# A change to a kernel

A Trainium2 kernel in raw Bass. Each change is traced through the code before it is run; then its result is given, and at the end why.

## The inputs

From the reference program:

~~~python
kernel_name = 'mk_xattn_ffn_d2_seqx_r4_553c8e'
~~~

The reference program's inputs, by name, type and shape:

~~~text
x: float32 [4, 512, 512]
ctx_2048: float32 [4, 512, 512]
mask_Bx1xS2_ff0: float32 [4, 1, 512]
L0_ffn_gate_w: float32 [64, 512]
L0_ffn_w_gate: float32 [64, 512, 352]
L0_ffn_w_up: float32 [64, 512, 352]
L0_ffn_w_down: float32 [64, 352, 512]
L0_ffn_sw_gate: float32 [512, 704]
L0_ffn_sw_up: float32 [512, 704]
L0_ffn_sw_down: float32 [704, 512]
L1_xattn_Wh: float32 [4, 128, 128]
L1_xattn_wg_w: float32 [512, 512]
L1_xattn_wo_w: float32 [512, 512]
L1_xattn_gn_gamma: float32 [512]
L1_xattn_gn_beta: float32 [512]
L1_ffn_router_w: float32 [16, 512]
L1_ffn_e_bias: float32 [16]
L1_ffn_gate_up_proj: float32 [16, 384, 512]
L1_ffn_down_proj: float32 [16, 512, 192]
L1_ffn_shared_gate_w: float32 [192, 512]
L1_ffn_shared_up_w: float32 [192, 512]
L1_ffn_shared_down_w: float32 [512, 192]
~~~

## The kernel

This version passes the check below. Parts that the changes do not touch are left out, as marked.

~~~python
import numpy as np
import concourse.bass as bass
from concourse import mybir
from contextlib import ExitStack
F32 = mybir.dt.float32
BF16 = mybir.dt.bfloat16
I32 = mybir.dt.int32
U32 = mybir.dt.uint32
ALU = mybir.AluOpType
ACT = mybir.ActivationFunctionType
AX = mybir.AxisListType
P = 128
B = 4
S = 512
D = 512
T = B * S
NT = T // P
KC = D // P
TB = S // P
LN_EPS = 1e-5
# ... lines 21 to 25 left out
E0, K0, I0, CAP = 64, 6, 352, 64
E1, K1, I1 = 16, 4, 192
IS0, IS1 = 2 * I0, I1
NH, HD = 4, 128
N_TILES0 = E0 * CAP // P
N_TILES1 = T * K1 // P + E1
# ... lines 32 to 38 stand in the diff
def chunks(width):
    return [(c, min(P, width - c)) for c in range(0, width, P)]
class Chain:
    def __init__(self, eng, sem):
        self.eng, self.sem, self.n = eng, sem, 0
    def __call__(self, ins):
        ins.then_inc(self.sem, 1)
        self.n += 1
        self.eng.wait_ge(self.sem, self.n)
class Program:
    def __init__(self, nc, dram, ctx):
        self.nc, self.dram, self.ctx, self.sems = nc, dram, ctx, []
        self.bank = [ctx.enter_context(nc.psum_tensor(f"bank{i}", [P, 512], F32)) for i in range(8)]
        self.x = self.sb(ctx, "x_res", [P, NT, D])
        self.xnT = None
        self.const = self.sb(ctx, "const", [P, C_ALL])
        self.up = self.sb(ctx, "up", [P, P], BF16)
        self.ones = self.sb(ctx, "ones", [P, P], BF16)
        self.tile_expert = self.sb(ctx, "tile_expert", [P, N_TILES1], I32)
        self.ident = self.const[:, C_ID:C_ID + P]
    def sb(self, ctx, name, shape, dt=F32):
        return ctx.enter_context(self.nc.sbuf_tensor(name, shape, dt))
    def hold_xnT(self, ctx, name):
        self.xnT = self.sb(ctx, name, [P, KC, T])
    def sem(self, name):
        self.sems.append(self.nc.alloc_semaphore(name=name))
        return self.sems[-1]
# ... lines 66 to 69 left out
def rsqrt_steps(nc, link, out, var, sd, tmp):
    link(nc.vector.reciprocal(out, sd))
    link(nc.vector.tensor_tensor(tmp, out, out, ALU.mult))
    link(nc.vector.tensor_tensor(tmp, tmp, var, ALU.mult))
    link(nc.vector.tensor_scalar(tmp, tmp, -0.5, 1.5, ALU.mult, ALU.add))
    link(nc.vector.tensor_tensor(out, out, tmp, ALU.mult))
def cross_attention(pg):
    nc, x, bank = pg.nc, pg.x, pg.bank
    with ExitStack() as ctx:
        def sb(name, shape, dt=F32):
            return pg.sb(ctx, "xa_" + name, shape, dt)
        c = sb("context", [P, NT, S])
        xh = sb("normed", [P, NT, D])
        mask = sb("mask", [P, B, S])
# ... lines 84 to 89 left out
        stats = sb("stats", [P, NT, 6])
        mv = sb("mv", [P, NT, 2])
        var = sb("var", [P, NT])
        sd = sb("sd", [P, NT])
        rs = sb("rs", [P, NT])
        tmp = sb("tmp", [P, NT])
# ... lines 96 to 106 left out
        var_ready = pg.sem("xa_var_ready")
        sd_ready = pg.sem("xa_sd_ready")
        normed = pg.sem("xa_normed")
# ... lines 110 to 113 left out
        turned = pg.sem("xa_turned")
        copied = pg.sem("xa_copied")
# ... lines 116 to 123 left out
        with nc.Block() as block:
# ... lines 125 to 234 left out
            def _(pe):
                def turn(n):
# ... lines 237 to 243 left out
                    last.then_inc(turned, 1)
                def multiply(n):
                    pe.wait_ge(copied, n + 1)
# ... lines 247 to 252 left out
                for n in range(NT):
                    if n % TB == 0 and n:
                        multiply(n - 1)
                    turn(n)
# ... lines 257 to 263 stand in the diff
        stats = pg.sb(ctx, name + "_stats", [P, NT, 6])
        mv = pg.sb(ctx, name + "_mv", [P, NT, 2])
        var = pg.sb(ctx, name + "_var", [P, NT])
        sd = pg.sb(ctx, name + "_sd", [P, NT])
        rs = pg.sb(ctx, name + "_rs", [P, NT])
        tmp = pg.sb(ctx, name + "_tmp", [P, NT])
        dve = pg.sem(name + "_dve")
        var_ready = pg.sem(name + "_var_ready")
        sd_ready = pg.sem(name + "_sd_ready")
        normed = pg.sem(name + "_normed")
# ... lines 274 to 280 stand in the diff
                link = Chain(v, dve)
                for n in range(NT):
                    last = nc.vector.bn_stats(stats[:, n, :], x[:, n, :])
                link(last)
                for n in range(NT):
                    last = nc.vector.bn_aggr(mv[:, n, :], stats[:, n, :])
                link(last)
                link(nc.vector.tensor_scalar(var[:], mv[:, :, 1], LN_EPS, None, ALU.add))
                nc.vector.tensor_copy(tmp[:], var[:]).then_inc(var_ready, 1)
                v.wait_ge(sd_ready, 1)
                rsqrt_steps(nc, link, rs[:], var[:], sd[:], tmp[:])
                for n in range(NT):
                    if n >= 4:
                        v.wait_ge(turned, n - 3)
# ... lines 295 to 299 left out
            def _(act):
                act.wait_ge(var_ready, 1)
                nc.scalar.activation(sd[:], var[:], ACT.Sqrt).then_inc(sd_ready, 1)
                for n in range(NT):
                    act.wait_ge(turned, n + 1)
                    nc.scalar.copy(pg.xnT[:, :, n * P:(n + 1) * P],
                                   bank[n % 4][:].rearrange("p (k t) -> p k t", k=KC)).then_inc(copied, 1)
            @block.tensor
            def _(pe):
                for n in range(NT):
                    pe.wait_ge(normed, n + 1)
                    if n >= 4:
                        pe.wait_ge(copied, n - 3)
                    for k in range(KC):
                        last = nc.tensor.transpose(bank[n % 4][:, k * P:(k + 1) * P], xh[:, n % 4, k * P:(k + 1) * P],
                                                   pg.ident)
                    last.then_inc(turned, 1)
            if rows is not None:
                @block.sync
                def _(sp):
# ... lines 320 to 334 stand in the diff
    parts = chunks(W)
    NP = len(parts)
    name = f"r{layer}_"
    groups = T // 512
    slot_list = dram[f"list{layer}"]
    n_slots = (N_TILES0 if first else N_TILES1) * P
    with ExitStack() as ctx:
        def sb(n, shape, dt=F32):
            return pg.sb(ctx, name + n, shape, dt)
        router = sb("router", [P, KC, E])
        if not first:
            gate_up = sb("gate_up", [P, KC, 2 * W])
            down = sb("down", [P, NP, D])
            silu = sb("silu", [P, 2, 512])
            hT = sb("hT", [P, NP, 512])
        bias = sb("bias", [P, E])
        logits = sb("logits", [P, NT, E])
        value = sb("value", [P, NT, E])
        top = sb("top", [P, NT, 8])
        top_at = sb("top_at", [P, NT, 8], U32)
        at = sb("at", [P, NT, 8])
        chosen = sb("chosen", [P, NT, K, E], BF16)
        work = sb("work", [P, 4, K, E])
        mask = sb("mask", [P, NT, E], BF16)
        before = sb("before", [P, NT + 1, E], BF16)
        pos = sb("pos", [P, NT, E])
        slot = sb("slot", [P, NT, K])
        kept = sb("kept", [P, NT, K])
        total = sb("total", [P, NT])
# ... lines 364 to 366 left out
        after = sb("after", [P, N_TILES1, E]) if not first else None
        tok = sb("tok", [P, NT, 1], I32)
        slots = sb("slots", [P, NT, K], I32)
# ... lines 370 to 372 left out
        router_in = pg.sem(name + "router_in")
# ... lines 374 to 378 left out
        logits_copied = pg.sem(name + "logits_copied")
        sig_ready = pg.sem(name + "sig_ready")
        shifted = pg.sem(name + "shifted")
        exp_ready = pg.sem(name + "exp_ready")
        masks_ready = pg.sem(name + "masks_ready")
        pos_ready = pg.sem(name + "pos_ready")
        slots_ready = pg.sem(name + "slots_ready")
        gated = pg.sem(name + "gated")
        silued = pg.sem(name + "silued")
        multiplied = pg.sem(name + "multiplied")
        downed = pg.sem(name + "downed")
        summed = pg.sem(name + "summed")
        now_ready = pg.sem(name + "now_ready")
        waited = pg.sem(name + "waited")
        x_stored = pg.sem(name + "x_stored")
        scattered = [pg.sem(f"{name}scattered{i}") for i in range(2)]
        with nc.Block() as block:
# ... lines 396 to 619 left out
            def _(pool):
# ... lines 621 to 639 left out
                pool.wait_ge(scattered[0], 16 * K * NT // 2)
                pool.wait_ge(scattered[1], 16 * K * NT // 2)
class Experts0:
    def __init__(self, pg, ctx):
        self.nc, self.dram = pg.nc, pg.dram
        self.full, self.rest = I0 // P, I0 % P
        self.gate_up = pg.sb(ctx, "e0_gate_up", [P, 2, 2, KC, 2 * I0])
        self.down = pg.sb(ctx, "e0_down", [P, 2, 2, self.full, D])
        self.down_rest = pg.sb(ctx, "e0_down_rest", [self.rest, 2, 2, D])
        self.gu_in = [[pg.sem(f"e0_gu_in{i}_{e}") for e in range(2)] for i in range(2)]
        self.down_in = [pg.sem(f"e0_down_in{i}") for i in range(2)]
    def load_gate_up(self, sp, j, i, e):
        sp.dma_start(self.gate_up[:, i, e], self.dram["gate_up0"][j, :, e]).then_inc(self.gu_in[i][e], 16)
# ... lines 653 to 670 stand in the diff
        entries = sb("entries", [P, N, 2], I32)
        second = sb("second", [M, N, 2], I32)
        ids = [sb(f"ids{i}", [P, 1], I32) for i in range(2)]
        targets = [sb(f"targets{i}", [M, 2], I32) for i in range(2)]
        rows = [sb(f"rows{i}", [P, D]) for i in range(2)]
        xT = sb("xT", [P, KC, P])
        silu = sb("silu", [P, W])
# ... lines 678 to 688 stand in the diff
        rows_in = [pg.sem(f"e0_rows_in{i}") for i in range(2)]
        cleared = pg.sem("e0_cleared")
        added = [pg.sem(f"e0_added{e}") for e in range(2)]
# ... lines 692 to 694 left out
        gated = pg.sem("e0_gated")
        silued = pg.sem("e0_silued")
        h_ready = pg.sem("e0_h_ready")
        h_turned = pg.sem("e0_h_turned")
        hT_ready = pg.sem("e0_hT_ready")
# ... lines 700 to 712 stand in the diff
                def load_gate_up(j, i):
                    sp.wait_ge(gated, j - 1)
                    sp.wait_ge(gu_in[1 - i][1], (j - 2 + i) * 8 + 16)
                    weights.load_gate_up(sp, j, i, 0)
                    sp.wait_ge(down_in[i], (j - 2 - i) * 16 + 32)
                    weights.load_gate_up(sp, j, i, 1)
                def load_down(j, i):
                    sp.wait_ge(downed, j - 1)
                    if not (isinstance(j, int) and j == N - 1):
                        sp.wait_ge(gu_in[1 - i][0], (j + i) * 8 + 16)
                    weights.load_down(sp, j, i)
# ... lines 724 to 751 stand in the diff
                def gather(j, i):
                    if not (isinstance(j, int) and j < 2):
                        pool.wait_ge(rows_in[i], (j - i) * 8)
                    nc.gpsimd.tensor_copy(ids[i][:], entries[:, j, 0:1]).then_inc(ids_ready, 1)
# ... lines 756 to 758 left out
                    pool.sem_inc(waited, 1)
                    nc.gpsimd.indirect_dma_start(
                        out=rows[i][:], out_offset=None, in_=dram["rows"],
                        in_offset=bass.IndirectOffsetOnAxis(ap=ids[i][:, 0:1], axis=0),
                        bounds_check=T - 1, oob_is_err=False).then_inc(rows_in[i], 16)
# ... lines 764 to 800 left out
            def _(pe):
# ... lines 802 to 806 left out
                def gate(j, i):
# ... lines 808 to 818 left out
                    last.then_inc(gated, 1)
# ... lines 820 to 824 left out
                def go_down(j, i):
# ... lines 826 to 828 left out
                    for c, (o, w) in enumerate(parts):
                        for e in range(2):
                            r = slice(e * M, (e + 1) * M)
                            rhs = down[:, i, e, c, :] if c < full else down_rest[:, i, e, :]
# ... lines 833 to 881 stand in the diff
                    act.wait_ge(row_turned, j + 1)
                    nc.scalar.copy(xT[:], bank[2][:].rearrange("p (k t) -> p k t", k=KC)).then_inc(xT_ready, 1)
# ... lines 884 to 894 stand in the diff
                    nc.scalar.activation(y[i][:], bank[4][:], ACT.Copy,
                                         scale=entries[:, j, 1:2].bitcast(F32)).then_inc(y_ready, 1)
                def unit(u, last_unit=False):
# ... lines 898 to 916 stand in the diff
                    v.wait_ge(silued, j + 1)
                    nc.vector.tensor_tensor(h[:], silu[:], bank[1][:, 0:W], ALU.mult).then_inc(h_ready, 1)
                def copy_hT(j):
                    v.wait_ge(h_turned, j + 1)
# ... lines 921 to 952 stand in the diff
    piece = W // 2
    parts = [(0, piece), (piece, piece)]
    NP = len(parts)
    name = "e1_"
    with ExitStack() as ctx:
        def sb(n, shape, dt=F32):
            return pg.sb(ctx, name + n, shape, dt)
        gate_up = sb("gate_up", [P, 2, KC, 2 * W])
        down = sb("down", [piece, 2, NP, D])
        entries = sb("entries", [P, n_tiles, 2], I32)
        ids = [sb(f"ids{i}", [P, 1], I32) for i in range(2)]
        targets = [sb(f"targets{i}", [P, 1], I32) for i in range(2)]
        rows = [sb(f"rows{i}", [P, D]) for i in range(2)]
        xT = sb("xT", [P, 2, KC, P])
        silu = sb("silu", [P, 2, W])
        h = sb("h", [P, 2, W])
        hT = sb("hT", [P, NP, P])
# ... lines 970 to 981 left out
        gated = pg.sem(name + "gated")
        silued = pg.sem(name + "silued")
# ... lines 984 to 986 left out
        downed = pg.sem(name + "downed")
        y_ready = pg.sem(name + "y_ready")
        waited = pg.sem(name + "waited")
# ... lines 990 to 1006 left out
                def load_down(j, i, again):
                    w = expert(j)
                    if again:
                        sp.wait_ge(downed, done(j) - 2)
                        hold()
                    sp.dma_start(down[:, i], dram["down1"][w]).then_inc(down_in[i], 16)
# ... lines 1013 to 1177 left out
        summed = pg.sem("routed_summed")
        with nc.Block() as block:
            @block.sync
            def _(sp):
                for b in range(B):
                    for e in range(2):
                        sp.dma_start(y[e][:, TB * b:TB * b + TB, :], pg.dram[f"total0_{e}"][b * S:(b + 1) * S, :].rearrange(
                            "(n p) d -> p n d", p=P)).then_inc(fetched[b], 16)
            @block.vector
            def _(v):
                for b in range(B):
                    four = slice(TB * b, TB * b + TB)
                    v.wait_ge(fetched[b], 32)
                    nc.vector.tensor_tensor(x[:, four, :], x[:, four, :], y[0][:, four, :], ALU.add).then_inc(summed, 1)
                    v.wait_ge(summed, b + 1)
                    nc.vector.tensor_tensor(x[:, four, :], x[:, four, :], y[1][:, four, :], ALU.add)
def retention(pg):
    nc, x, xnT, bank, dram = pg.nc, pg.x, pg.xnT, pg.bank, pg.dram
# ... lines 1196 to 1202 left out
    nc, xnT, bank, dram = pg.nc, pg.xnT, pg.bank, pg.dram
    def sb(n, shape, dt=F32):
        return pg.sb(ctx, "rt_" + n, shape, dt)
# ... lines 1206 to 1224 left out
        def _(sp):
            def load(h, i, again):
                if again:
                    sp.wait_ge(projected, (h - 1) * 12)
                    sp.wait_ge(weighed, (h - 1) * TB)
                sp.dma_start(wh[i][:], dram["wh"][h]).then_inc(head_in[i], 16)
                sp.dma_start(cT[i][:], dram["contextT"][h]).then_inc(head_in[i], 16)
                sp.dma_start(decay[i][:], dram["decay"][h]).then_inc(head_in[i], 16)
            load(0, 0, False)
            load(1, 1, False)
            for h in range(2, NH):
                load(h, h % 2, True)
        @block.gpsimd
        def _(pool):
            nc.gpsimd.memset(aT[:], 1.0).then_inc(ones_ready, 1)
# ... lines 1240 to 1309 left out
    nc, x, xnT, bank, dram = pg.nc, pg.x, pg.xnT, pg.bank, pg.dram
    def sb(n, shape, dt=F32):
        return pg.sb(ctx, "ro_" + n, shape, dt)
# ... lines 1313 to 1318 left out
    stats = sb("stats", [P, NT, 6])
    mv = sb("mv", [P, NT, 2])
    var = sb("var", [P, NT])
    sd = sb("sd", [P, NT])
    rs = sb("rs", [P, NT])
    tmp = sb("tmp", [P, NT])
    wg_in, wo_in, gb_in = pg.sem("ro_wg_in"), pg.sem("ro_wo_in"), pg.sem("ro_gb_in")
    dve = pg.sem("ro_dve")
    var_ready, sd_ready = pg.sem("ro_var_ready"), pg.sem("ro_sd_ready")
    centred = pg.sem("ro_centred")
    scaled = pg.sem("ro_scaled")
    normed = pg.sem("ro_normed")
    gated = pg.sem("ro_gated")
    wy_ready = pg.sem("ro_wy_ready")
    turned = pg.sem("ro_turned")
    copied = pg.sem("ro_copied")
# ... lines 1335 to 1338 left out
        def _(sp):
            sp.dma_start(wg[:], dram["wg"]).then_inc(wg_in, 16)
            sp.dma_start(gamma[:], dram["gamma"]).then_inc(gb_in, 16)
            sp.dma_start(beta[:], dram["beta"]).then_inc(gb_in, 16)
            sp.dma_start(wo[:], dram["wo"]).then_inc(wo_in, 16)
        @block.gpsimd
        def _(pool):
            pool.wait_ge(gb_in, 32)
            for n in range(NT):
                pool.wait_ge(centred, n + 1)
                nc.gpsimd.tensor_tensor(o[:, n, :], o[:, n, :], gamma[:], ALU.mult).then_inc(scaled, 1)
                pool.wait_ge(scaled, n + 1)
                nc.gpsimd.tensor_tensor(o[:, n, :], o[:, n, :], beta[:], ALU.add).then_inc(normed, 1)
# ... lines 1352 to 1423 left out
def copy_rows(pg, rows, out):
    nc = pg.nc
    done = pg.sem("out_done")
    with nc.Block() as block:
        @block.sync
        def _(sp):
            for b in range(B):
                sp.dma_start(out[b * S:(b + 1) * S, :], rows[b * S:(b + 1) * S, :]).then_inc(done, 16)
            sp.wait_ge(done, 16 * B)
def store_x(pg, out):
    nc = pg.nc
    done = pg.sem("out_done")
    with nc.Block() as block:
        @block.sync
        def _(sp):
            for n in range(NT):
                sp.dma_start(out[n * P:(n + 1) * P, :], pg.x[:, n, :]).then_inc(done, 16)
            sp.wait_ge(done, 16 * NT)
STAGES = 4
def build(nc, dram, out):
    with ExitStack() as ctx:
        pg = Program(nc, dram, ctx)
# ... lines 1446 to 1457 stand in the diff
            with ExitStack() as scope:
                pg.hold_xnT(scope, "xnT1")
                layernorm(pg, "ln1")
# ... lines 1461 to 1467 stand in the diff
        else:
            store_x(pg, out)
def decay_table():
    gamma = (1.0 - 2.0 ** (-5.0 - np.arange(NH, dtype=np.float32))).astype(np.float32)
    at = np.arange(S, dtype=np.float32)
    expo = at[None, :] - at[:, None]
# ... lines 1474 to 1487 left out
def kernel(**inputs):
# ... lines 1489 to 1522 left out
    dram, sent = {}, {}
    for name, v in arrays.items():
        v = np.ascontiguousarray(v)
        sent[f"in_{name}"] = v
        dram[name] = nc.dram_tensor(f"in_{name}", v.shape, mybir.dt.from_np(v.dtype), kind="ExternalInput").ap()
    dram["rows"] = nc.dram_tensor("rows", (T, D), F32).ap()
    dram["turned_rows"] = nc.dram_tensor("turned_rows", (UNITS, P, KC, UNIT), F32).ap()
    for layer, tiles in ((0, N_TILES0), (1, N_TILES1)):
        dram[f"list{layer}"] = nc.dram_tensor(f"list{layer}", (tiles * P, 2), I32).ap()
    for e in range(2):
        dram[f"total0_{e}"] = nc.dram_tensor(f"total0_{e}", (T + P, D), F32).ap()
    dram["total1"] = nc.dram_tensor("total1", (T + P, D), F32).ap()
# ... lines 1535 to 1538 left out
~~~

## The check

Each version is built for the chip and then run in the instruction-level simulator with its race detector on. The run must end, and the outputs must be finite and agree with the reference within bounds. A version can fail by a data race, a semaphore race, a deadlock, NaN or inf, wrong values, a read of memory that it has not written, or a refusal by the build. The simulator fills memory that was never written with NaN and refuses most reads of bytes that still belong to an earlier tile. The race detector takes semaphore waits and drains, with what follows from them, as order. Queue order serves between TensorE's matmuls and transposes, except in the row-tile case below; on another engine it does not order a compute instruction's write after an earlier compute instruction's read, whatever the distance. It also counts as data races, when nothing orders them, two engines on one PSUM bank and 32-partition quadrant, reads included; two matmuls from different row tiles of one tiling mode into one bank and quadrant; and two Pool instructions in which different Q7 cores both read or both write the same 16 partitions, the cores being counted from each operand's start partition. A wait on an engine's compute instruction covers its earlier compute instructions. Most reads of SBUF or PSUM bytes last written under another tensor's name are refused, padding included.

## Change 1, to the kernel above

~~~diff
--- before.py
+++ after.py
@@ -32,7 +32,8 @@
 AHEAD = 2
 UNIT = 2 * P
 UNITS = T // UNIT
-STEP = N_TILES0 // UNITS
+UNITS0 = UNITS // 2
+STEP = N_TILES0 // (UNITS - UNITS0)
 SKIPPED = 1 << 20
 C_ID, C_UP, C_IOTA, C_TOK, C_START = 0, 128, 256, 320, 336
 C_ALL = C_START + N_TILES1
@@ -257,7 +258,7 @@
                     if n % TB:
                         multiply(n - 1)
                 multiply(NT - 1)
-def layernorm(pg, name, rows=None, turned_rows=None):
+def layernorm(pg, name, rows=None):
     nc, x, bank = pg.nc, pg.x, pg.bank
     with ExitStack() as ctx:
         xh = pg.sb(ctx, name + "_normed", [P, 4, D])
@@ -274,7 +275,6 @@
         turned = pg.sem(name + "_turned")
         copied = pg.sem(name + "_copied")
         stored = [pg.sem(f"{name}_stored{i}") for i in range(4)]
-        unit_stored = pg.sem(name + "_unit_stored")
         with nc.Block() as block:
             @block.vector
             def _(v):
@@ -320,15 +320,340 @@
                     for n in range(NT):
                         sp.wait_ge(normed, n + 1)
                         sp.dma_start(rows[n * P:(n + 1) * P, :], xh[:, n % 4, :]).then_inc(stored[n % 4], 16)
-                        if turned_rows is not None and n % 2:
-                            sp.wait_ge(copied, n + 1)
-                            sp.dma_start(turned_rows[n // 2],
-                                         pg.xnT[:, :, (n - 1) * P:(n + 1) * P]).then_inc(unit_stored, 16)
                     for i in range(4):
                         sp.wait_ge(stored[i], 16 * (NT // 4))
-                    if turned_rows is not None:
-                        sp.wait_ge(unit_stored, 16 * (NT // 2))
-def route(pg, layer, out=None, preload=None):
+class Shared0:
+    def __init__(self, pg, ctx):
+        self.pg, self.nc, self.parts = pg, pg.nc, chunks(IS0)
+        self.n = len(self.parts)
+        self.gate_up = pg.sb(ctx, "s0_gate_up", [P, KC, 2 * IS0])
+        self.down = pg.sb(ctx, "s0_down", [P, self.n, D])
+        self.silu = pg.sb(ctx, "s0_silu", [P, 2, UNIT])
+        self.hT = pg.sb(ctx, "s0_hT", [P, self.n, UNIT])
+        self.weights_in = pg.sem("s0_weights_in")
+        self.gated = pg.sem("s0_gated")
+        self.silued = pg.sem("s0_silued")
+        self.multiplied = pg.sem("s0_multiplied")
+        self.downed = pg.sem("s0_downed")
+        self.summed = pg.sem("s0_summed")
+        self.waited = pg.sem("s0_waited")
+    def load(self, sp):
+        sp.dma_start(self.gate_up[:], self.pg.dram["shared_gate_up0"]).then_inc(self.weights_in, 16)
+        for c, (o, w) in enumerate(self.parts):
+            sp.dma_start(self.down[0:w, c, :], self.pg.dram["shared_down0"][o:o + w, :]).then_inc(self.weights_in, 16)
+    def tensor(self, pe, u, piece, xT, xT_in, arrived):
+        nc, bank, n = self.nc, self.pg.bank, self.n
+        if piece < n:
+            c, (o, w) = piece, self.parts[piece]
+            if c == 0:
+                pe.wait_ge(xT_in, arrived)
+            elif c == 1:
+                pe.wait_ge(self.summed, 2 * u + 1)
+            else:
+                pe.wait_ge(self.multiplied, u * n + c - 1)
+            if w < P:
+                pe.sem_inc(self.waited, 1)
+            for half in range(2):
+                for k in range(KC):
+                    last = nc.tensor.matmul(bank[5 + c % 2][0:w, half * UNIT:(half + 1) * UNIT],
+                                            self.gate_up[:, k, half * IS0 + o:half * IS0 + o + w], xT[:, k, :],
+                                            start=(k == 0), stop=(k == KC - 1))
+            last.then_inc(self.gated, 1)
+        else:
+            t = piece - n
+            if t == 0:
+                pe.wait_ge(self.multiplied, u * n + n)
+            for c, (o, w) in enumerate(self.parts):
+                last = nc.tensor.matmul(bank[7 - t][:], self.hT[0:w, c, t * P:(t + 1) * P], self.down[0:w, c, :],
+                                        start=(c == 0), stop=(c == n - 1))
+            last.then_inc(self.downed, 1)
+    def scalar(self, act, u, piece):
+        if piece < self.n:
+            w = self.parts[piece][1]
+            act.wait_ge(self.gated, u * self.n + piece + 1)
+            self.nc.scalar.activation(self.silu[0:w, piece % 2, :], self.pg.bank[5 + piece % 2][0:w, 0:UNIT],
+                                      ACT.Silu).then_inc(self.silued, 1)
+    def vector(self, v, u, piece):
+        nc, bank, x = self.nc, self.pg.bank, self.pg.x
+        if piece < self.n:
+            w = self.parts[piece][1]
+            v.wait_ge(self.silued, u * self.n + piece + 1)
+            if piece == 0:
+                v.wait_ge(self.downed, 2 * u + 1)
+            nc.vector.tensor_tensor(self.hT[0:w, piece, :], self.silu[0:w, piece % 2, :],
+                                    bank[5 + piece % 2][0:w, UNIT:2 * UNIT], ALU.mult).then_inc(self.multiplied, 1)
+        else:
+            t = piece - self.n
+            v.wait_ge(self.downed, 2 * u + t + 2)
+            nc.vector.tensor_tensor(x[:, 2 * u + t, :], x[:, 2 * u + t, :], bank[7 - t][:],
+                                    ALU.add).then_inc(self.summed, 1)
+def route0(pg, experts, shared):
+    nc, x, bank, dram = pg.nc, pg.x, pg.bank, pg.dram
+    E, K = E0, K0
+    KEPT = UNITS0 * UNIT // P
+    with ExitStack() as ctx:
+        def sb(n, shape, dt=F32):
+            return pg.sb(ctx, "r0_" + n, shape, dt)
+        xnT = sb("xnT", [P, KC, (KEPT + TB) * P])
+        xh = sb("normed", [P, TB, D])
+        router = sb("router", [P, KC, E])
+        stats = sb("stats", [P, TB, 6])
+        mv = sb("mv", [P, NT, 2])
+        var = sb("var", [P, NT])
+        sd = sb("sd", [P, NT])
+        rs = sb("rs", [P, NT])
+        tmp = sb("tmp", [P, NT])
+        logits = sb("logits", [P, 2, TB, E])
+        value = sb("value", [P, TB, E])
+        top = sb("top", [P, TB, 8])
+        top_at = sb("top_at", [P, TB, 8], U32)
+        top_i = sb("top_i", [P, TB, K], I32)
+        at = sb("at", [P, TB, 8])
+        high = sb("high", [P, TB, K])
+        chosen = sb("chosen", [P, TB, K, E], BF16)
+        work = sb("work", [P, TB, K, E], BF16)
+        count = sb("count", [P, TB, E])
+        mask = sb("mask", [P, TB, E], BF16)
+        before = sb("before", [P, TB + 1, E], BF16)
+        place = sb("place", [P, TB, E], BF16)
+        slot = sb("slot", [P, TB, K])
+        kept = sb("kept", [P, TB, K])
+        total = sb("total", [P, TB])
+        slots = sb("slots", [P, NT, K], I32)
+        entries = sb("entries", [P, NT, K, 2], I32)
+        router_in = pg.sem("r0_router_in")
+        dve = pg.sem("r0_dve")
+        var_ready, sd_ready = pg.sem("r0_var_ready"), pg.sem("r0_sd_ready")
+        normed = pg.sem("r0_normed")
+        row_stored = [pg.sem(f"r0_row_stored{i}") for i in range(TB)]
+        unit_stored = pg.sem("r0_unit_stored")
+        turned, copied = pg.sem("r0_turned"), pg.sem("r0_copied")
+        routed = pg.sem("r0_routed")
+        logits_copied = pg.sem("r0_logits_copied")
+        masks_ready = pg.sem("r0_masks_ready")
+        placed = pg.sem("r0_placed")
+        shifted, exp_ready = pg.sem("r0_shifted"), pg.sem("r0_exp_ready")
+        slots_ready = pg.sem("r0_slots_ready")
+        scattered = pg.sem("r0_scattered")
+        def column(n):
+            return n * P if n < KEPT else (KEPT + n % TB) * P
+        def half(b):
+            return slice(b % 2 * TB * E, (b % 2 + 1) * TB * E)
+        with nc.Block() as block:
+            @block.sync
+            def _(sp):
+                sp.dma_start(router[:], dram["router0"]).then_inc(router_in, 16)
+                shared.load(sp)
+                for b in range(B):
+                    for n in range(TB * b, TB * b + TB):
+                        sp.wait_ge(normed, n + 1)
+                        sp.dma_start(dram["rows"][n * P:(n + 1) * P, :], xh[:, n % TB, :]).then_inc(row_stored[n % TB], 16)
+                    for n in range(TB * b, TB * b + TB, 2):
+                        if n >= KEPT:
+                            sp.wait_ge(copied, n + 2)
+                            sp.dma_start(dram["turned_rows"][n // 2], xnT[:, :, column(n):column(n) + UNIT]
+                                         ).then_inc(unit_stored, 16)
+                    if b < 2:
+                        experts.preload(sp, b)
+                for i in range(TB):
+                    sp.wait_ge(row_stored[i], 16 * B)
+                sp.wait_ge(unit_stored, 16 * (NT - KEPT) // 2)
+            @block.gpsimd
+            def _(pool):
+                for n in range(NT):
+                    if n % TB == 0:
+                        pool.wait_ge(slots_ready, n // TB + 1)
+                    for k in range(K):
+                        nc.gpsimd.indirect_dma_start(
+                            out=dram["list0"], out_offset=bass.IndirectOffsetOnAxis(ap=slots[:, n, k:k + 1], axis=0),
+                            in_=entries[:, n, k, :], in_offset=None, bounds_check=N_TILES0 * P - 1,
+                            oob_is_err=False).then_inc(scattered, 16)
+                pool.wait_ge(scattered, 16 * K * NT)
+            @block.tensor
+            def _(pe):
+                def turn(n):
+                    pe.wait_ge(normed, n + 1)
+                    if n >= 2:
+                        pe.wait_ge(copied, n - 1)
+                    for k in range(KC):
+                        last = nc.tensor.transpose(bank[n % 2][:, k * P:(k + 1) * P], xh[:, n % TB, k * P:(k + 1) * P],
+                                                   pg.ident)
+                    last.then_inc(turned, 1)
+                def choose(n):
+                    pe.wait_ge(copied, n + 1)
+                    at = half(n // TB).start + n % TB * E
+                    for k in range(KC):
+                        last = nc.tensor.matmul(bank[2][:, at:at + E], xnT[:, k, column(n):column(n) + P],
+                                                router[:, k, :], start=(k == 0), stop=(k == KC - 1))
+                    if n % TB == TB - 1:
+                        last.then_inc(routed, 1)
+                def turn_batch(b):
+                    if b >= 2:
+                        pe.wait_ge(logits_copied, b - 1)
+                    turn(TB * b)
+                    for n in range(TB * b + 1, TB * b + TB):
+                        turn(n)
+                        choose(n - 1)
+                    choose(TB * b + TB - 1)
+                def place_batch(b):
+                    pe.wait_ge(masks_ready, b + 1)
+                    nc.tensor.matmul(bank[3][:, half(b)], pg.up[:], mask[:], start=True, stop=False)
+                    nc.tensor.matmul(bank[3][:, half(b)], pg.ones[:], before[:, 0:TB, :], start=False,
+                                     stop=True).then_inc(placed, 1)
+                pe.wait_ge(router_in, 16)
+                turn_batch(0)
+                pe.wait_ge(shared.weights_in, 16 * (shared.n + 1))
+                for b in range(B):
+                    for piece in range(STEP):
+                        shared.tensor(pe, b, piece, xnT[:, :, b * UNIT:(b + 1) * UNIT], copied, 2 * b + 2)
+                        if piece == 2:
+                            place_batch(b)
+                        if piece == 3 and b + 1 < B:
+                            turn_batch(b + 1)
+            @block.scalar
+            def _(act):
+                def root(b):
+                    act.wait_ge(var_ready, b + 1)
+                    nc.scalar.activation(sd[:, TB * b:TB * b + TB], var[:, TB * b:TB * b + TB],
+                                         ACT.Sqrt).then_inc(sd_ready, 1)
+                def copies(b):
+                    for n in range(TB * b, TB * b + TB):
+                        act.wait_ge(turned, n + 1)
+                        if n >= KEPT + TB and n % 2 == 0:
+                            act.wait_ge(unit_stored, 16 * ((n - TB - KEPT) // 2 + 1))
+                        nc.scalar.copy(xnT[:, :, column(n):column(n) + P],
+                                       bank[n % 2][:].rearrange("p (k t) -> p k t", k=KC)).then_inc(copied, 1)
+                    act.wait_ge(routed, b + 1)
+                    nc.scalar.copy(logits[:, b % 2], bank[2][:, half(b)].rearrange("p (n e) -> p n e", e=E)
+                                   ).then_inc(logits_copied, 1)
+                root(0)
+                copies(0)
+                for b in range(B):
+                    for piece in range(STEP):
+                        shared.scalar(act, b, piece)
+                        if piece == 1 and b + 1 < B:
+                            root(b + 1)
+                        if piece == 3:
+                            if b + 1 < B:
+                                copies(b + 1)
+                            act.wait_ge(shifted, b + 1)
+                            nc.scalar.activation(value[:], value[:], ACT.Exp)
+                            nc.scalar.activation(top[:], top[:], ACT.Exp).then_inc(exp_ready, 1)
+            @block.vector
+            def _(v):
+                link = Chain(v, dve)
+                def measure(b):
+                    tiles = range(TB)
+                    for n in tiles:
+                        last = nc.vector.bn_stats(stats[:, n, :], x[:, TB * b + n, :])
+                    link(last)
+                    for n in tiles:
+                        last = nc.vector.bn_aggr(mv[:, TB * b + n, :], stats[:, n, :])
+                    link(last)
+                    four = slice(TB * b, TB * b + TB)
+                    nc.vector.tensor_scalar(var[:, four], mv[:, four, 1], LN_EPS, None, ALU.add).then_inc(var_ready, 1)
+                def normalise(b):
+                    four = slice(TB * b, TB * b + TB)
+                    v.wait_ge(sd_ready, b + 1)
+                    rsqrt_steps(nc, link, rs[:, four], var[:, four], sd[:, four], tmp[:, four])
+                    for n in range(TB * b, TB * b + TB):
+                        if b:
+                            v.wait_ge(turned, n - TB + 1)
+                            v.wait_ge(row_stored[n % TB], 16 * b)
+                        nc.vector.tensor_scalar(xh[:, n % TB, :], x[:, n, :], mv[:, n, 0:1], rs[:, n:n + 1],
+                                                ALU.subtract, ALU.mult).then_inc(normed, 1)
+                iota = pg.const[:, C_IOTA:C_IOTA + E]
+                def rank(b):
+                    v.wait_ge(logits_copied, b + 1)
+                    for n in range(TB):
+                        last = nc.vector.max(top[:, n, :], logits[:, b % 2, n, :])
+                    link(last)
+                    for n in range(TB):
+                        last = nc.vector.max_index(top_at[:, n, :], top[:, n, :], logits[:, b % 2, n, :])
+                    link(last)
+                    link(nc.vector.tensor_copy(at[:], top_at[:]))
+                def choose():
+                    for n in range(TB):
+                        last = nc.vector.tensor_tensor(chosen[:, n], at[:, n, 0:K].unsqueeze(2).to_broadcast([P, K, E]),
+                                                       iota.unsqueeze(1).to_broadcast([P, K, E]), ALU.is_equal)
+                    link(last)
+                def count_choices():
+                    for n in range(TB):
+                        last = nc.vector.tensor_reduce(count[:, n, :], chosen[:, n].rearrange("p k e -> p e k"), AX.X,
+                                                       ALU.add)
+                    link(last)
+                    link(nc.vector.tensor_copy(mask[:], count[:]))
+                    link(nc.vector.tensor_copy(before[:, 0, :], before[:, TB, :]))
+                    for n in range(TB):
+                        ins = nc.vector.tensor_tensor(before[:, n + 1, :], before[:, n, :], mask[:, n, :], ALU.add)
+                        if n < TB - 1:
+                            link(ins)
+                    ins.then_inc(masks_ready, 1)
+                def shift(b):
+                    link(nc.vector.tensor_tensor(value[:], logits[:, b % 2], top[:, :, 0:1].to_broadcast([P, TB, E]),
+                                                 ALU.subtract))
+                    link(nc.vector.tensor_copy(total[:], top[:, :, 0]))
+                    nc.vector.tensor_tensor(top[:], top[:], total[:].unsqueeze(2).to_broadcast([P, TB, 8]),
+                                            ALU.subtract).then_inc(shifted, 1)
+                def weigh_places(b):
+                    v.wait_ge(placed, b + 1)
+                    link(nc.vector.tensor_scalar(place[:], bank[3][:, half(b)].rearrange("p (n e) -> p n e", e=E),
+                                                 float(CAP), None, ALU.min))
+                    for n in range(TB):
+                        last = nc.vector.tensor_tensor(work[:, n], chosen[:, n],
+                                                       place[:, n, :].unsqueeze(1).to_broadcast([P, K, E]), ALU.mult)
+                    link(last)
+                def find_slots(b):
+                    four = slice(TB * b, TB * b + TB)
+                    for n in range(TB):
+                        last = nc.vector.tensor_reduce(slot[:, n, :], work[:, n], AX.X, ALU.add)
+                    link(last)
+                    nc.vector.tensor_scalar(kept[:], slot[:], float(CAP), None, ALU.is_lt)
+                    link(nc.vector.tensor_scalar(top_i[:], top_at[:, :, 0:K].bitcast(I32), 1, None,
+                                                 ALU.logical_shift_right))
+                    link(nc.vector.tensor_copy(high[:], top_i[:]))
+                    link(nc.vector.scalar_tensor_tensor(out=slot[:], in0=slot[:], scalar=float(N_TILES0), in1=high[:],
+                                                        op0=ALU.mult, op1=ALU.add))
+                    link(nc.vector.tensor_scalar(top_i[:], top_at[:, :, 0:K].bitcast(I32), 1, None, ALU.bitwise_and))
+                    link(nc.vector.tensor_copy(high[:], top_i[:]))
+                    link(nc.vector.scalar_tensor_tensor(out=slot[:], in0=high[:], scalar=float(CAP * N_TILES0),
+                                                        in1=slot[:], op0=ALU.mult, op1=ALU.add))
+                    link(nc.vector.tensor_tensor(slot[:], slot[:], kept[:], ALU.mult))
+                    link(nc.vector.tensor_scalar(kept[:], kept[:], float(-SKIPPED), float(SKIPPED), ALU.mult, ALU.add))
+                    link(nc.vector.tensor_tensor(slot[:], slot[:], kept[:], ALU.add))
+                    nc.vector.tensor_copy(slots[:, four, :], slot[:])
+                    v.wait_ge(exp_ready, b + 1)
+                    link(nc.vector.tensor_reduce(total[:], value[:], AX.X, ALU.add))
+                    link(nc.vector.reciprocal(total[:], total[:]))
+                    nc.vector.tensor_tensor(entries[:, four, :, 1].bitcast(F32), top[:, :, 0:K],
+                                            total[:].unsqueeze(2).to_broadcast([P, TB, K]),
+                                            ALU.mult).then_inc(slots_ready, 1)
+                v.sem_inc(shared.summed, 1)
+                v.sem_inc(shared.downed, 1)
+                measure(0)
+                normalise(0)
+                nc.vector.memset(before[:, TB, :], 0.0)
+                for n in range(NT):
+                    nc.vector.tensor_copy(entries[:, n, :, 0], pg.const[:, C_TOK + n:C_TOK + n + 1].to_broadcast([P, K]))
+                for b in range(B):
+                    rank(b)
+                    shared.vector(v, b, 0)
+                    choose()
+                    shared.vector(v, b, 1)
+                    count_choices()
+                    if b + 1 < B:
+                        measure(b + 1)
+                    shared.vector(v, b, 2)
+                    if b + 1 < B:
+                        normalise(b + 1)
+                    shift(b)
+                    shared.vector(v, b, 3)
+                    weigh_places(b)
+                    shared.vector(v, b, 4)
+                    find_slots(b)
+                    for piece in range(5, STEP):
+                        shared.vector(v, b, piece)
+def route1(pg, out, layer=1, preload=None):
     nc, x, xnT, bank, dram = pg.nc, pg.x, pg.xnT, pg.bank, pg.dram
     first = layer == 0
     E, K, W = (E0, K0, 0) if first else (E1, K1, IS1)
@@ -653,18 +978,16 @@
     def load_down(self, sp, j, i):
         sp.dma_start(self.down[:, i], self.dram["down0"][j]).then_inc(self.down_in[i], 16)
         sp.dma_start(self.down_rest[:, i], self.dram["down_rest0"][j]).then_inc(self.down_in[i], 16)
-    def preload(self, sp):
-        for j in range(2):
-            for e in range(2):
-                self.load_gate_up(sp, j, j, e)
-            self.load_down(sp, j, j)
-def experts_and_shared0(pg, weights):
-    nc, x, bank, dram = pg.nc, pg.x, pg.bank, pg.dram
+    def preload(self, sp, j):
+        for e in range(2):
+            self.load_gate_up(sp, j, j, e)
+        self.load_down(sp, j, j)
+def experts_and_shared0(pg, weights, shared):
+    nc, bank, dram = pg.nc, pg.bank, pg.dram
     gate_up, down, down_rest, gu_in, down_in = (weights.gate_up, weights.down, weights.down_rest, weights.gu_in,
                                                 weights.down_in)
     full, W, M, N = weights.full, I0, CAP, N_TILES0
-    parts, s_parts = chunks(W), chunks(IS0)
-    NC = len(s_parts)
+    parts = chunks(W)
     with ExitStack() as ctx:
         def sb(n, shape, dt=F32):
             return pg.sb(ctx, "e0_" + n, shape, dt)
@@ -678,11 +1001,7 @@
         h = sb("h", [P, W])
         hT = sb("hT", [P, len(parts), P])
         y = [sb(f"y{i}", [P, D]) for i in range(2)]
-        s_gate_up = sb("s_gate_up", [P, KC, 2 * IS0])
-        s_down = sb("s_down", [P, NC, D])
         s_xT = sb("s_xT", [P, KC, UNIT])
-        s_silu = sb("s_silu", [P, 2, UNIT])
-        s_hT = sb("s_hT", [P, NC, UNIT])
         entries_in = pg.sem("e0_entries_in")
         ids_ready = pg.sem("e0_ids_ready")
         targets_ready = pg.sem("e0_targets_ready")
@@ -700,13 +1019,7 @@
         downed = pg.sem("e0_downed")
         y_ready = pg.sem("e0_y_ready")
         waited = pg.sem("e0_waited")
-        s_weights_in = pg.sem("e0_s_weights_in")
         s_xT_in = pg.sem("e0_s_xT_in")
-        s_gated = pg.sem("e0_s_gated")
-        s_silued = pg.sem("e0_s_silued")
-        s_multiplied = pg.sem("e0_s_multiplied")
-        s_downed = pg.sem("e0_s_downed")
-        s_summed = pg.sem("e0_s_summed")
         with nc.Block() as block:
             @block.sync
             def _(sp):
@@ -724,28 +1037,24 @@
                 lines = dram["list0"].rearrange("(p t) c -> p t c", p=P)
                 sp.dma_start(entries[:], lines).then_inc(entries_in, 16)
                 sp.dma_start(second[:], lines[M:P]).then_inc(entries_in, 16)
-                sp.dma_start(s_xT[:], dram["turned_rows"][0]).then_inc(s_xT_in, 16)
-                sp.dma_start(s_gate_up[:], dram["shared_gate_up0"]).then_inc(s_weights_in, 16)
-                for c, (o, w) in enumerate(s_parts):
-                    sp.dma_start(s_down[0:w, c, :], dram["shared_down0"][o:o + w, :]).then_inc(s_weights_in, 16)
+                sp.dma_start(s_xT[:], dram["turned_rows"][UNITS0]).then_inc(s_xT_in, 16)
                 load_gate_up(2, 0)
                 load_gate_up(3, 1)
                 load_down(2, 0)
-                def unit(u):
-                    j = u * STEP
-                    load_gate_up(j + 4, 0)
-                    load_down(j + 3, 1)
-                    sp.wait_ge(s_gated, (u + 1) * NC)
-                    sp.dma_start(s_xT[:], dram["turned_rows"][u + 1]).then_inc(s_xT_in, 16)
-                    load_gate_up(j + 5, 1)
-                    load_down(j + 4, 0)
-                    load_gate_up(j + 6, 0)
-                    load_down(j + 5, 1)
-                    load_gate_up(j + 7, 1)
-                    load_down(j + 6, 0)
+                def unit(u, last_unit=False):
+                    j = u * STEP + 4
+                    for r in range(0, STEP if not last_unit else STEP - 4, 2):
+                        load_gate_up(j + r, 0)
+                        load_down(j + r - 1, 1)
+                        if r == STEP - 4:
+                            sp.wait_ge(shared.gated, (u + UNITS0 + 1) * shared.n)
+                            sp.dma_start(s_xT[:], dram["turned_rows"][u + UNITS0 + 1]).then_inc(s_xT_in, 16)
+                        load_gate_up(j + r + 1, 1)
+                        load_down(j + r, 0)
                 unit(0)
-                with sp.Fori(1, UNITS - 1) as u:
+                with sp.Fori(1, UNITS - UNITS0 - 1) as u:
                     unit(u)
+                unit(UNITS - UNITS0 - 1, True)
                 load_down(N - 1, 1)
             @block.gpsimd
             def _(pool):
@@ -833,49 +1142,19 @@
                             last = nc.tensor.matmul(bank[4][r, :], hT[0:w, c, r], rhs,
                                                     start=(c == 0), stop=(c == len(parts) - 1))
                     last.then_inc(downed, 1)
-                def shared_chunk(u, c):
-                    o, w = s_parts[c]
-                    if c == 0:
-                        pe.wait_ge(s_xT_in, u * 16 + 16)
-                    elif c == 1:
-                        pe.wait_ge(s_summed, 2 * u + 1)
-                    else:
-                        pe.wait_ge(s_multiplied, u * NC + c - 1)
-                    if w < P:
-                        pe.sem_inc(waited, 1)
-                    for half in range(2):
-                        for k in range(KC):
-                            last = nc.tensor.matmul(bank[5 + c % 2][0:w, half * UNIT:(half + 1) * UNIT],
-                                                    s_gate_up[:, k, half * IS0 + o:half * IS0 + o + w], s_xT[:, k, :],
-                                                    start=(k == 0), stop=(k == KC - 1))
-                    last.then_inc(s_gated, 1)
-                def shared_down(u, n):
-                    if n == 0:
-                        pe.wait_ge(s_multiplied, u * NC + NC)
-                    for c, (o, w) in enumerate(s_parts):
-                        last = nc.tensor.matmul(bank[7 - n][:], s_hT[0:w, c, n * P:(n + 1) * P], s_down[0:w, c, :],
-                                                start=(c == 0), stop=(c == NC - 1))
-                    last.then_inc(s_downed, 1)
-                def shared(u, piece):
-                    if piece < NC:
-                        shared_chunk(u, piece)
-                    else:
-                        shared_down(u, piece - NC)
                 def unit(u, last_unit=False):
                     for r in range(STEP):
                         j = u * STEP + r
                         gate(j, r % 2)
-                        shared(u, 2 * r)
+                        shared.tensor(pe, u + UNITS0, r, s_xT, s_xT_in, u * 16 + 16)
                         turn_h(j)
                         if not (last_unit and r == STEP - 1):
                             turn_rows(j + 1, 1 - r % 2)
-                        shared(u, 2 * r + 1)
                         go_down(j, r % 2)
                 turn_rows(0, 0)
-                pe.wait_ge(s_weights_in, 16 * (NC + 1))
-                with pe.Fori(0, UNITS - 1) as u:
+                with pe.Fori(0, UNITS - UNITS0 - 1) as u:
                     unit(u)
-                unit(UNITS - 1, True)
+                unit(UNITS - UNITS0 - 1, True)
             @block.scalar
             def _(act):
                 def copy_xT(j):
@@ -884,11 +1163,6 @@
                 def silus(j):
                     act.wait_ge(gated, j + 1)
                     nc.scalar.activation(silu[:], bank[0][:, 0:W], ACT.Silu).then_inc(silued, 1)
-                def shared_silu(u, c):
-                    w = s_parts[c][1]
-                    act.wait_ge(s_gated, u * NC + c + 1)
-                    nc.scalar.activation(s_silu[0:w, c % 2, :], bank[5 + c % 2][0:w, 0:UNIT],
-                                         ACT.Silu).then_inc(s_silued, 1)
                 def store(j, i):
                     act.wait_ge(downed, j + 1)
                     act.wait_ge(sums_done, j + 1)
@@ -898,19 +1172,16 @@
                     for r in range(STEP):
                         j = u * STEP + r
                         silus(j)
-                        if 2 * r < NC:
-                            shared_silu(u, 2 * r)
+                        shared.scalar(act, u + UNITS0, r)
                         if not (last_unit and r == STEP - 1):
                             copy_xT(j + 1)
-                        if 2 * r + 1 < NC:
-                            shared_silu(u, 2 * r + 1)
                         store(j, r % 2)
                 act.wait_ge(entries_in, 32)
                 act.sem_inc(y_ready, 1)
                 copy_xT(0)
-                with act.Fori(0, UNITS - 1) as u:
+                with act.Fori(0, UNITS - UNITS0 - 1) as u:
                     unit(u)
-                unit(UNITS - 1, True)
+                unit(UNITS - UNITS0 - 1, True)
             @block.vector
             def _(v):
                 def multiply(j):
@@ -921,32 +1192,13 @@
                     nc.vector.tensor_copy(hT[:, 0:full, :], bank[3][:, 0:full * P].rearrange("p (c t) -> p c t", c=full))
                     w = parts[full][1]
                     nc.vector.tensor_copy(hT[0:w, full, :], bank[3][0:w, full * P:(full + 1) * P]).then_inc(hT_ready, 1)
-                def shared_multiply(u, c):
-                    w = s_parts[c][1]
-                    v.wait_ge(s_silued, u * NC + c + 1)
-                    if c == 0:
-                        v.wait_ge(s_downed, 2 * u + 1)
-                    nc.vector.tensor_tensor(s_hT[0:w, c, :], s_silu[0:w, c % 2, :], bank[5 + c % 2][0:w, UNIT:2 * UNIT],
-                                            ALU.mult).then_inc(s_multiplied, 1)
-                def shared_add(u, n):
-                    v.wait_ge(s_downed, 2 * u + n + 2)
-                    at = u * 2 + n
-                    nc.vector.tensor_tensor(x[:, at, :], x[:, at, :], bank[7 - n][:], ALU.add).then_inc(s_summed, 1)
-                def shared(u, piece):
-                    if piece < NC:
-                        shared_multiply(u, piece)
-                    else:
-                        shared_add(u, piece - NC)
                 v.sem_inc(h_ready, 1)
-                v.sem_inc(s_summed, 1)
-                v.sem_inc(s_downed, 1)
-                with v.Fori(0, UNITS) as u:
+                with v.Fori(0, UNITS - UNITS0) as u:
                     for r in range(STEP):
                         j = u * STEP + r
                         multiply(j)
-                        shared(u, 2 * r)
+                        shared.vector(v, u + UNITS0, r)
                         copy_hT(j)
-                        shared(u, 2 * r + 1)
 def expert_tiles1(pg, total):
     nc, bank, dram = pg.nc, pg.bank, pg.dram
     n_tiles, W = N_TILES1, I1
@@ -1446,12 +1698,9 @@
         cross_attention(pg)
         if STAGES > 1:
             with ExitStack() as weights:
-                experts = Experts0(pg, weights)
-                with ExitStack() as scope:
-                    pg.hold_xnT(scope, "xnT0")
-                    layernorm(pg, "ln0", rows=dram["rows"], turned_rows=dram["turned_rows"])
-                    route(pg, 0, preload=experts.preload)
-                experts_and_shared0(pg, experts)
+                experts, shared = Experts0(pg, weights), Shared0(pg, weights)
+                route0(pg, experts, shared)
+                experts_and_shared0(pg, experts, shared)
             add_routed(pg)
             pg.clear_semaphores()
         if STAGES > 2:
@@ -1461,7 +1710,7 @@
                 retention(pg)
                 if STAGES > 3:
                     layernorm(pg, "ln2", rows=dram["rows"])
-                    route(pg, 1, dram["total1"])
+                    route1(pg, dram["total1"])
         if STAGES > 3:
             expert_tiles1(pg, dram["total1"])
             copy_rows(pg, dram["total1"], out)
~~~

### Trace

1. The hunks, in order.
 - Constants: UNITS = 8, new UNITS0 = 4, STEP = 32 // 4 = 8.
 - `layernorm`: loses `turned_rows` and `unit_stored`.
 - New `Shared0`: weights, `silu`, `hT`, seven semaphores, banks 5 to 7.
 - New `route0`: per-batch norm, turn, routing and half of the shared expert. Banks 0/1 turn, 2 logits, 3 places. `xnT` has 12 tile columns and `xh` has 4.
 - `route` becomes `route1`.
 - `preload(sp, j)` loads one slot.
 - `experts_and_shared0`: units 4 to 7 only, one shared piece per tile, `turned_rows[UNITS0]` first.
 - `build`: calls the new functions.

2. Constants. IS0 = 704 gives parts 5 × 128 + 64, so n = 6. Pieces are 6 + 2 = 8 = STEP. KEPT = 4 × 256 / 128 = 8 tiles. Units 0 to 3 run in `route0`, 4 to 7 in the experts, and `2 * u + t` reaches tile 15. The counts agree.

3. Space in `route0`, per partition. Permanent tensors take 32768 + 1664 + 256 + 256 + 320 = 35264. `Experts0` takes 45056 + 16384 + 8192 = 69632. `Shared0` takes 22528 + 12288 + 2048 + 6144 = 43008. `route0` takes about 48112, of which `xnT` is 24576 and `xh` 8192. The sum is 196016 bytes, against about 208 KiB. It fits.

4. Shared pieces. Does bank 6 collide between piece 1 and the add of `bank[7 - t]` with t = 1? Piece 1 waits `self.summed, 2 * u + 1`. The seed is 1 and each unit adds 2, so the previous unit's adds are done; that frees bank 7 too. Piece 2 rewrites bank 5 after `multiplied` u·6 + 1, which is piece 0's multiply. Down t = 0 waits u·6 + 6, so bank 6 is free for t = 1. `hT` is rewritten after `downed` 2u + 1. All closed, in both blocks, because the counts carry on at 24 for u = 4.

5. Turning. `turn(n)` waits `copied, n - 1`, the copy of tile n − 2 from the same bank. `choose(4)` writes bank 2 with no `logits_copied` wait for b = 1; can ACT still be reading bank 2 for batch 0? `choose(4)` waits `copied` ≥ 5, and ACT issues that copy after the logits copy of batch 0. A wait on an engine's compute instruction covers its earlier compute instructions, so this closes. Bank 3: `place_batch(b + 1)` waits `masks_ready`, raised after `weigh_places(b)`. The `start=True` of each completed group clears bits, not data, as the Trainium skill's PSUM page says.

6. `xh`. `normalise(1)`, n = 4, waits `turned` ≥ 1 and `row_stored[0]` ≥ 16. For n = 12 it waits `turned` ≥ 9 and `row_stored[0]` ≥ 48. Each slot has its own semaphore, with one store in flight on it. Closed.

7. VectorE hazards. Does `rank(b + 1)` rewrite `top` while the entries product of `find_slots(b)` reads it? Piece 5 raises `multiplied` after that product, PE waits for it, and piece 6 waits `downed`. That orders it. VectorE rewrites `total` and `value` only behind `link` or `exp_ready`. `mask` and `before` are rewritten after `placed`. `count` is fp32, so no reduction goes to bf16. Places are capped at 64 and exact in bf16. The slot is pos·32 + (e >> 1) + (e & 1)·2048, which matches `(p t) c`. `logits` half b is rewritten by `copies(b + 2)`, after ACT waited `shifted` b + 1. Closed.

8. Deadlock, b = 0. ACT piece 1 needs PE piece 1, whose `summed` is seeded. `root(1)` needs `measure(1)`, which follows vector piece 1. PE's `place_batch(0)` needs masks, raised before `measure(1)`. `turn_batch(1)` needs `normalise(1)`, which waits `silued` 3 and `sd_ready` 2, both already reachable. `exp_ready` comes after `copies(1)` and `shifted` 1. No cycle. At b = 3 the `b + 1 < B` guards drop the same pieces on PE, ACT and VectorE.

9. The spill columns of `xnT`. `column(n)` for n ≥ 8 gives (8 + n % 4)·128, so tiles 8 to 11 use columns 8 to 11 and tiles 12 to 15 reuse them. Among the readers to be waited for are the SP stores of units 4 and 5:
 `sp.wait_ge(copied, n + 2)` then `sp.dma_start(dram["turned_rows"][n // 2], ...).then_inc(unit_stored, 16)`.
 SP issues n = 8 at `copied` ≥ 10 and n = 10 at `copied` ≥ 12, with no wait on `unit_stored` between them. Both may be in flight on one semaphore.

10. The wait on it. ACT has `act.wait_ge(unit_stored, 16 * ((n - TB - KEPT) // 2 + 1))`. For n = 12 the value is 16·(0 // 2 + 1) = 16; for n = 14 it is 32. Can the 16 be made of increments of both stores? The Trainium skill's page on DMA says completion is not FIFO per issuing engine, that each participating DMA engine posts its own +1, and that with two DMAs in flight on one semaphore a wait for the first one's count can pass early. So 16 can be met by, say, 10 from unit 4 and 6 from unit 5. The copy of tile 12 would then overwrite columns that unit 4's store still reads.

11. Does another chain order the stores before that wait? ACT at n = 12 first waits `turned` ≥ 13, which rests on `normed` ≥ 13. That rests on `row_stored[0]` ≥ 48, the row store of tile 8. SP issued it before both unit stores, and it says nothing about them. SP's full wait, `16 * (NT - KEPT) // 2` = 64, is at the end. No other wait names `unit_stored`. The 32 at n = 14 is full for units 4 and 5; can unit 6 fill it? Unit 6 waits `copied` ≥ 14, which follows tile 13's copy. ACT may reach the wait for n = 14 while SP issues unit 6, so 32 is also reachable from three stores. The suspicion stands. In the old block `unit_stored` was waited only at its full final count.

12. Other places. `scattered` is waited once, at 16·96, its full count. `weights_in` is waited at 112, full. `row_stored` at the end is 64 each. In the experts, `s_xT` for unit u + 5 loads after `shared.gated` (u + 5)·6, the last reading chunk of unit u + 4. One load is in flight at a time, since the gated pieces needed the previous arrival. With STEP = 8, `r == STEP - 4` sits after tiles j + 4 and j + 3 are requested, and the last unit stops at r = 2, then `load_down(31, 1)`: covered.

13. `list0`. `route0` scatters only the taken slots, and the experts read all 4096 lines. The lines that would fill the remaining slots are left out, so nothing is concluded there.

14. Weighing. The data hazard on `xnT` is a consequence of the ambiguous wait. The wait itself, `unit_stored` ≥ 16 with two unordered stores of 16 each, holds on every schedule as a missing order, whatever the timing. The forecast is a semaphore race at ACT's wait before the copy of tile 12.

Verdict before the run: it fails with a semaphore race (chance of passing: 13 in 100).

### Result

The version failed with a semaphore race.

~~~text
SemaphoreRace: Activation (I-1578) waits for semaphore $147 r0_unit_stored >= 16, which can be met by SP (I-719) (incremented it to 16) and also by SP (I-721) (incremented it to 32): on hardware the wait may pass after either.
~~~

## Trying a fix

Steps 9 to 11 found it. SP (I-719) and SP (I-721) are the `turned_rows` stores of units 4 and 5. Both add 16 to `r0_unit_stored`, so the Activation wait (I-1578) for 16 before tile 12's copy can pass on either store's increments.

~~~diff
--- before.py
+++ after.py
@@ -427,5 +427,5 @@
         normed = pg.sem("r0_normed")
         row_stored = [pg.sem(f"r0_row_stored{i}") for i in range(TB)]
-        unit_stored = pg.sem("r0_unit_stored")
+        unit_stored = [pg.sem(f"r0_unit_stored{i}") for i in range(2)]
         turned, copied = pg.sem("r0_turned"), pg.sem("r0_copied")
         routed = pg.sem("r0_routed")
@@ -453,10 +453,11 @@
                             sp.wait_ge(copied, n + 2)
                             sp.dma_start(dram["turned_rows"][n // 2], xnT[:, :, column(n):column(n) + UNIT]
-                                         ).then_inc(unit_stored, 16)
+                                         ).then_inc(unit_stored[n // 2 % 2], 16)
                     if b < 2:
                         experts.preload(sp, b)
                 for i in range(TB):
                     sp.wait_ge(row_stored[i], 16 * B)
-                sp.wait_ge(unit_stored, 16 * (NT - KEPT) // 2)
+                for i in range(2):
+                    sp.wait_ge(unit_stored[i], 16 * (NT - KEPT) // 4)
             @block.gpsimd
             def _(pool):
@@ -521,5 +522,5 @@
                         act.wait_ge(turned, n + 1)
                         if n >= KEPT + TB and n % 2 == 0:
-                            act.wait_ge(unit_stored, 16 * ((n - TB - KEPT) // 2 + 1))
+                            act.wait_ge(unit_stored[n // 2 % 2], 16 * ((n - TB - KEPT) // 4 + 1))
                         nc.scalar.copy(xnT[:, :, column(n):column(n) + P],
                                        bank[n % 2][:].rearrange("p (k t) -> p k t", k=KC)).then_inc(copied, 1)
~~~

Units 4 and 6 now count on one semaphore, 5 and 7 on the other. Each ACT wait asks for 16. Unit 6 is stored only after tile 13's copy and unit 7 after tile 15's, so their increments follow the waits. The closing waits are 32 each, the full counts. One semaphore more and no new ordering cycle are small risks; a fault elsewhere in the rewritten routing, or the left-out filling of `list0`, could still show. Chance of passing: 80 in 100.

The patched version passed the check.

The run confirms that two semaphores remove the reported race, and the simulator found no second fault; the patched version was not run on a chip. The patch cures the fault and gives up nothing of the change: the stores of units 4 and 5 may still be in flight together. The closing waits of 32 are the full count of two stores each. The printed lines show no other place to mend.

## Why change 1 failed

The deciding rule comes from the Trainium skill's DMA page: completion is not FIFO per issuing engine, and with two DMAs in flight on one semaphore a wait for the first one's count can pass early. Before the change `unit_stored` was waited on only at its full final count, and `xnT` kept separate columns for each tile, so no intermediate count guarded a reuse.

By that page a chip could be harmed too: tile 12's copy can overwrite columns that unit 4's store still reads. This was not run on a chip.

The trace in hindsight. Steps 9 and 10 decided it, and they hold. Step 11 rightly ruled out a rescue through `row_stored[0]` ≥ 48.

Step 11 also named a second ambiguous wait, 32 before tile 14, which unit 6's store can help fill. The run stopped before reporting it. The patched version does not have it: that wait is now 16 on the semaphore of units 5 and 7, and unit 7's store needs tile 15's copy, which follows the wait.

Step 13 rested on left-out lines and concluded nothing. The patched version's pass settles, for the simulator, the questions of space, deadlock and slot lists in steps 3, 8 and 13.

To carry over. When a change makes a buffer be reused while DMA stores from it share one semaphore, check each intermediate wait: if a later store can be issued before that wait is met, its increments can fill the count, so give each slot in flight its own semaphore or wait for the full count of the stores in flight.
